# A change to a kernel

A Trainium2 kernel in raw Bass. Each change is traced through the code before it is run; then its result is given, and at the end why.

## The inputs

From the reference program:

~~~python
kernel_name = 'mk_gnn_preln_d4_gnn_r32_f04e7c'
~~~

The reference program's inputs, by name, type and shape:

~~~text
x: float32 [3125, 256]
src: int32 [50000]
dst: int32 [50000]
edge_attr_64: float32 [50000, 64]
edge_type_8: int32 [50000]
edge_weight: float32 [50000]
L0_gnn_weight: float32 [8, 256, 256]
L0_gnn_h_bias: float32 [256]
L0_gnn_loop_weight: float32 [256, 256]
L1_gnn_W1_self: float32 [256, 512]
L1_gnn_W1_neigh: float32 [256, 512]
L1_gnn_b1: float32 [512]
L1_gnn_W2_pool: float32 [512, 512]
L1_gnn_b2_pool: float32 [512]
L1_gnn_W2_self: float32 [512, 512]
L1_gnn_W2_neigh: float32 [512, 512]
L1_gnn_b2: float32 [512]
L1_gnn_W3_neigh: float32 [512, 512]
L1_gnn_b3: float32 [512]
L1_gnn_W4_self: float32 [512, 512]
L1_gnn_W4_neigh: float32 [512, 512]
L1_gnn_b4: float32 [512]
L1_gnn_W_fc: float32 [512, 256]
L1_gnn_b_fc: float32 [256]
L2_gnn_weight: float32 [256, 256]
L3_gnn_weight: float32 [320, 256]
L3_gnn_bias: float32 [256]
~~~

## The kernel

This version passes the check below. Parts that the changes do not touch are left out, as marked.

~~~python
from contextlib import ExitStack
import numpy as np
import concourse.bass as bass
from concourse import mybir
F32 = mybir.dt.float32
BF16 = mybir.dt.bfloat16
I32 = mybir.dt.int32
ALU = mybir.AluOpType
ACT = mybir.ActivationFunctionType
P = 128
UN = 5
def build_gnn(nc, x_in, src_in, dst_in, attr_in, type_in, weight_in,
# ... lines 13 to 15 left out
    N, D = x_in.shape
    (E,) = src_in.shape
    R = w0_in.shape[0]
    HID = w1s_in.shape[1]
    DE = attr_in.shape[1]
    T = 5 * (-(-N // (P * 5)))
    NP = T * P
# ... lines 23 to 29 left out
    GB = 8
    ROUNDS = 2 * GB * (-(-(E // P + T) // (2 * GB)))
    RI = ROUNDS // (2 * GB)
    assert (T - UN) % 2 == 0
    assert NP <= TOP_DEG and TOPS <= P
# ... lines 35 to 38 left out
    HC = 40
    HS = EC // HC
    assert EC % HC == 0 and HS % 2 == 0
    ZROW = NP
    REC = 3 * SPW + 3
    SPILLS = T + -(-E // SPW)
    KD, KH = D // P, HID // P
    HALVES = [(0, (T + 1) // 2), ((T + 1) // 2, T)]
    HW = HALVES[0][1] * P
    GATHERED = (0, 2, 5)
# ... lines 49 to 55 stand in the diff
    with ExitStack() as ctx:
        def sb(name, shape, dt=F32):
            return ctx.enter_context(nc.sbuf_tensor(name, shape, dt))
        def sem(name):
            return ctx.enter_context(nc.semaphore(name))
        def sems(prefix, names):
            return {n: sem(f"{prefix}_{n}") for n in names.split()}
        def dram(name, shape, dt=F32):
            return nc.dram_tensor(name, shape, dt)
        edge_rec = dram("edge_rec", [(E + CAP) * 3], I32)
        key_dram = dram("key_dram", [NP])
        node_rec = dram("node_rec", [NP, 3], I32)
        out_dram = dram("out_dram", [NP])
        table_x = dram("table_x", [NP, D])
        table0 = dram("table0", [NP + 1, R * D])
        table_h = dram("table_h", [NP + 1, D])
        table_hp = dram("table_hp", [NP + 1, HID])
        table_y = dram("table_y", [NP + 1, HID])
        table_g = dram("table_g", [NP + 1, D])
        table_2 = dram("table_2", [NP + 1, D])
        table_3 = dram("table_3", [NP + 1, D])
# ... lines 77 to 82 stand in the diff
        G = sb("G", [P, GB, HID])
        attr_sum = sb("attr_sum", [P, T, DE])
        idx = sb("idx", [P, 2, RC], I32)
        wt = sb("wt", [P, RC])
        round_tile = sb("round_tile", [1, RC], I32)
        wreg = sb("wreg", [P, 3 * KH * HID])
        tile_in = sb("tile_in", [P, 2, HID])
        tile_T = sb("tile_T", [P, 2, HID])
        stats = sb("stats", [P, T, 6])
        mv = sb("mv", [P, T, 2])
# ... lines 93 to 99 left out
        node_of = sb("node_of", [P, T], I32)
# ... lines 101 to 152 left out
        acc256 = acc[:, 0:T * D].rearrange("p (t f) -> p t f", t=T)
        POOL_AT = [*range(3 * UN, 5 * UN), *range(2 * UN), 13, 14, 10, 11, 12]
        assert HID == 2 * D and TI == 5
        Hflat = H[:, :, :].rearrange("p t f -> p (t f)")
# ... lines 157 to 165 left out
        UPPER = T * D
# ... lines 167 to 177 left out
        key_row = acc[:, 11 * EC:11 * EC + NP]
        cmp_out = acc[:, 11 * EC + NP:11 * EC + 2 * NP]
        after_keys = 11 * EC + 2 * NP
# ... lines 181 to 184 left out
        flat_in, flat_row, flat_row0 = [acc[:, 11 * EC + NP + k * UN * CAP:11 * EC + NP + (k + 1) * UN * CAP]
# ... lines 186 to 192 left out
        adj_in = [Gb[:, b * HW:(b + 1) * HW] for b in range(NB)]
# ... lines 194 to 197 left out
        adj_tile = [wreg_b[:, 2 * LO + 2 * HI:2 * LO + 2 * HI + NP].rearrange("p (h c) -> p h c", c=P),
                    acc[:, UPPER:UPPER + NP // 2].bitcast(BF16).rearrange("p (h c) -> p h c", c=P)]
# ... lines 200 to 207 left out
        def rows_of(n, some):
            return H[:, some, D:2 * D] if n == "3b" else H[:, some, 0:D]
        part1 = H[:, :, D:2 * D].bitcast(BF16)
        part2 = acc[:, UPPER:UPPER + UPPER // 2].bitcast(BF16).rearrange("p (t f) -> p t f", t=T)
        three = acc[:, 0:3 * UPPER // 2].bitcast(BF16).rearrange("p (k t f) -> p k t f", k=3, t=T)
        def part(n, k, some):
            if n in ("3a", "3b"):
                return three[:, k, some, :]
            return part2[:, some, :] if k == 1 else part1[:, some, (k // 2) * D:(k // 2 + 1) * D]
        def rest(n, i):
            at = (9600 if n in ("3a", "3b") else UPPER + UPPER // 2) + (i % 2) * UN * D
            return acc[:, at:at + UN * D].rearrange("p (t f) -> p t f", t=UN)
        def dense_out(t):
            j = t - HALVES[1][0] if t >= HALVES[1][0] else t
# ... lines 222 to 225 left out
            return Hflat[:, a:a + KH * HID].rearrange("p (k n) -> p k n", k=KH)
        f_left, f_leftT, f_F, f_M, f_S = [fold_buf(i) for i in range(5)]
        f_row = Hflat[0:1, KH * D + 5 * KH * HID:KH * D + 5 * KH * HID + 2 * HID].rearrange("p (a n) -> p a n", a=2)
        f_bias = tile_in[:, :, :].rearrange("p s f -> p (s f)").rearrange("p (a k n) -> p a k n", a=2, k=KH)
        f_bcol = stats[:, 0:4, 0:4]
        ld = sems("ld", "edges x zero_x w0 loopw zero keys nodes x2 l3 slots_out slots")
        pr = sems("pr", "const hot hist sums carry key turned pos placed nodes norm x flat out_counts out_stored out_in norm_in")
        win_in = [sem(f"win_in{i}") for i in range(TI)]
        spb = sems("spb", "run dve window stored")
        ea = sems("ea", "in0 in1 step sum dve load window")
        fo = sems("fo", "turned lhs done out left right bias bcol")
        made = "in turned lhs mm"
# ... lines 238 to 243 stand in the diff
             "t3": sems("t3", "kept"), "ro": sems("ro", "turned lhs mm made out")}
        SENDERS = "thp tv t2 ro".split()
        sent = [sem(f"sent{u}") for u in range(UN)]
        gather_in = [[sem(f"gather_in{h}_{u}") for u in range(GB)] for h in range(2)]
        rows_in = [sem(f"rows_in{h}") for h in range(2)]
        acc_done = sem("acc_done")
        sp_row_in = sem("sp_row_in")
        SPL = [{**sems(f"spl{n}", "dve load"), "row": sp_row_in} for n in range(7)]
        dve_chain = sem("dve_chain")
        act_chain = sem("act_chain")
        ln_var = sem("ln_var")
        ln_std = sem("ln_std")
        ln_ready = sem("ln_ready")
        whole = sem("whole")
        PER_PASS = GB + ROUNDS
# ... lines 259 to 278 left out
        class Chain:
            def __init__(self, eng, s):
                self.eng, self.sem, self.base, self.n = eng, s, 0, 0
            def __call__(self, ins):
                ins.then_inc(self.sem, 1)
                self.n += 1
            def sync(self):
                self.eng.wait_ge(self.sem, self.base + self.n)
# ... lines 287 to 331 left out
        def slot_sent(eng, ph, i, u):
            if not (isinstance(i, int) and i == 0):
                eng.wait_ge(sent[u], 16 * (SENDERS.index(ph) * TI + i))
        def lag(u):
            return 1 if u == 0 else 2
        def first_round(n):
            return GATHERED.index(n) * PER_PASS + GB
        def block_free(eng, k):
            if k % T == T - 1:
                eng.wait_ge(ds["mm"], k // BLOCKS * T + HALVES[k % BLOCKS // T][1])
            else:
                eng.wait_ge(ds["used"], k // T * (T - 1) + k % T + 1)
        def turning_bank(t):
            return ps_T[0] if t > HALF_T and (t - HALF_T) % 2 else ps_o[4]
        def product_bank(t):
            return ps_T[1] if t > HALF_T and (t - HALF_T) % 2 else ps_m
# ... lines 348 to 351 left out
        def _(sp):
            for a, v in enumerate((dst_in, src_in, type_in)):
                sp.dma_start(edge_i[:, a, :], v.rearrange("(p c) -> p c", p=EP)).then_inc(ld["edges"], 16)
            sp.dma_start(edge_i[:, 3, :].bitcast(F32), weight_in.rearrange("(p c) -> p c", p=EP))\
                .then_inc(ld["edges"], 16)
            FT = N // P
            sp.dma_start(x[:, 0:FT, :], x_in[0:FT * P, :].rearrange("(t p) f -> p t f", p=P)).then_inc(ld["x"], 16)
            sp.wait_ge(ld["zero_x"], 1)
            sp.dma_start(x[0:N - FT * P, FT, :], x_in[FT * P:N, :]).then_inc(ld["x"], 16)
            for r in range(R):
                sp.dma_start(w0[:, :, r * D:(r + 1) * D], w0_in[r].rearrange("(k p) n -> p k n", p=P))\
                    .then_inc(ld["w0"], 16)
            sp.dma_start(loopw, loop_in.rearrange("(k p) n -> p k n", p=P)).then_inc(ld["w0"], 16)
            sp.dma_start(biasA[:, 0:D], b0_in.rearrange("(a n) -> a n", a=1).to_broadcast([P, D]))\
                .then_inc(ld["w0"], 16)
            sp.wait_ge(pr["const"], 8)
            for table, width in ((table0, R * D), (table_h, D), (table_hp, HID), (table_y, HID),
                                 (table_g, D), (table_2, D), (table_3, D)):
                sp.dma_start(table[NP:NP + 1, :], zeros[0:1, 0:width]).then_inc(ld["zero"], 16)
            sp.dma_start(edge_rec[3 * E:3 * (E + CAP)].rearrange("(a n) -> a n", a=1),
                         zeros[0:1, 0:3 * CAP].bitcast(I32)).then_inc(ld["zero"], 16)
            sp.wait_ge(pr["hot"], 3)
            sp.dma_start(edge_rec[0:3 * E].rearrange("(p c) -> p c", p=EP), edge3.bitcast(I32)).then_inc(ld["zero"], 16)
            sp.wait_ge(pr["key"], 1)
            sp.dma_start(key_dram[:].rearrange("(h l) -> h l", l=P), hist[:, 4, :]).then_inc(ld["keys"], 16)
            sp.wait_ge(ld["keys"], 16)
            sp.dma_start(key_row, key_dram[:].rearrange("(a n) -> a n", a=1).to_broadcast([P, NP]))\
                .then_inc(ld["keys"], 16)
            sp.wait_ge(pr["placed"], 16 * T)
            sp.dma_start(recs[:, :, :], node_rec[:, :].rearrange("(t p) c -> p t c", p=P)).then_inc(ld["nodes"], 16)
            sp.dma_start(first_recs[:, :, :], node_rec[:, :].rearrange("(t p) c -> p t c", p=P)[0:1, :, :].to_broadcast([P, T, 3]))\
                .then_inc(ld["nodes"], 16)
            sp.dma_start(top_recs[:, :, :], node_rec[0:TOPS, :].rearrange("(a t) c -> a t c", a=1).to_broadcast([P, TOPS, 3]))\
                .then_inc(ld["nodes"], 16)
            def row_numbers(n):
                kind = 1 if n == 0 else 0
                g = GATHERED.index(n)
                def body(i):
                    for h in range(2):
                        for u in range(GB):
                            w(sp, gather_in[h][u], (g * RI + i) * 16)
# ... lines 393 to 398 stand in the diff
                row_numbers(n)
# ... lines 400 to 405 stand in the diff
                    sp.dma_start(wl3[:, 0:KD, :], wl3_in[0:D, :].rearrange("(k p) n -> p k n", p=P)).then_inc(ld["l3"], 16)
# ... lines 407 to 412 stand in the diff
            po.iota(iota_i[:, :], pattern=[[1, P]], base=0, channel_multiplier=0).then_inc(pr["const"], 1)
            po.iota(part_i[:, :], pattern=[[0, 1]], base=0, channel_multiplier=1).then_inc(pr["const"], 1)
            po.memset(ident[:, :], 0.0).then_inc(pr["const"], 1)
            po.memset(zeros, 0.0).then_inc(pr["const"], 1)
            po.memset(ones_row[:, :], 1.0).then_inc(pr["const"], 1)
            po.memset(upper, 1.0).then_inc(pr["const"], 1)
            po.wait_ge(pr["const"], 6)
            po.affine_select(out=ident[:, :], in_=ident[:, :], compare_op=ALU.not_equal, fill=1.0,
                             base=0, pattern=[[-1, P]], channel_multiplier=1).then_inc(pr["const"], 1)
            po.affine_select(out=upper, in_=upper, compare_op=ALU.is_gt, fill=0.0,
                             base=0, pattern=[[1, T]], channel_multiplier=-1).then_inc(pr["const"], 1)
            po.wait_ge(pr["pos"], 1)
            for t in range(T):
                po.indirect_dma_start(out=node_rec[:, :], out_offset=bass.IndirectOffsetOnAxis(ap=pos_i[:, t:t + 1], axis=0),
                                      in_=node_rec_s[:, t, :], in_offset=None).then_inc(pr["placed"], 16)
# ... lines 428 to 431 left out
            for t in range(T):
                po.indirect_dma_start(out=win[:, t, :], out_offset=None, in_=rec_row,
                                      in_offset=bass.IndirectOffsetOnAxis(ap=win_at[:, t:t + 1], axis=1))\
                    .then_inc(win_in[t // UN], 16)
            for t in range(T):
                po.wait_ge(L["t0"]["kept"], t + 1)
                po.indirect_dma_start(out=table_x[:, :], out_offset=bass.IndirectOffsetOnAxis(ap=pos_i[:, t:t + 1], axis=0),
                                      in_=x[:, t, :], in_offset=None).then_inc(pr["x"], 16)
            po.wait_ge(pr["flat"], TI)
            q_total = po.value_load(small_i[0:1, 3, 0:1], min_val=0, max_val=SPILLS)
            with po.If(q_total):
                with po.Fori(0, T) as t:
                    n = po.value_load(small_i[0:1, 1, bass.ds(t, 1)], min_val=0, max_val=SPILLS)
                    first = po.value_load(small_i[0:1, 2, bass.ds(t, 1)], min_val=0, max_val=SPILLS)
                    with po.If(n):
                        with po.Fori(0, n) as j:
                            q = nc.s_assert_within(po.snap(first + j), 0, SPILLS - 1, skip_runtime_bounds_check_because="the windows counted by this program are below their bound")
                            po.wait_ge(spb["dve"], 1 + SPB_PER * q + SPB_AT)
                            apart(po)
                            po.indirect_dma_start(out=sp_win[:, :], out_offset=None, in_=rec_row,
                                                  in_offset=bass.IndirectOffsetOnAxis(ap=sp_at[:, :], axis=1))\
                                .then_inc(spb["window"], 16)
                            po.wait_ge(spb["dve"], 1 + SPB_PER * q + SPB_PER)
# ... lines 455 to 478 stand in the diff
            def spilled_rows(n, table, width):
                S = SPL[n]
                with po.If(q_total):
                    if n in PASS:
                        k = (1, 4, 6).index(n)
                        if n == 1:
                            po.wait_ge(ds["out"], (PASS[n] + 1) * T)
                        else:
                            po.wait_ge(ds["rows"], k * T)
                        for t in range(T):
                            po.indirect_dma_start(out=table, out_offset=bass.IndirectOffsetOnAxis(ap=node_of[:, t:t + 1], axis=0),
                                                  in_=H[:, t, 0:D], in_offset=None).then_inc(ds["sent"], 16)
                        po.wait_ge(ds["sent"], 16 * T * (k + 1))
                    with po.Fori(0, q_total) as q:
                        po.wait_ge(S["dve"], q * (2 * SPW) + 1)
                        po.dma_start(sp_rec[:, :], spill[bass.ds(q, 1), :, :].rearrange("q p c -> p (q c)"))\
                            .then_inc(S["load"], 16)
                        with po.Fori(0, SPW) as j:
                            po.wait_ge(S["dve"], (q * SPW + j) * 2 + 2)
                            apart(po)
                            po.indirect_dma_start(out=sp_row[:, 0:width], out_offset=None, in_=table,
                                                  in_offset=bass.IndirectOffsetOnAxis(ap=sp_idx[:, :], axis=0))\
# ... lines 501 to 504 left out
            def gathers(n, table, width):
                g = GATHERED.index(n)
                def body(i):
                    for h in range(2):
                        po.wait_ge(rows_in[h], (g * RI + i + 1) * 16)
                        for u in range(GB):
                            if width == HID or isinstance(i, int) and i == 0:
                                po.wait_ge(acc_done, g * PER_PASS + i * 2 * GB + h * GB + u + 1 if width == HID
                                           else g * PER_PASS + (GB if h else u + 1))
                            else:
                                po.wait_ge(acc_done, g * PER_PASS + (i - 1) * 2 * GB + h * GB + u + 1 + GB)
                            apart(po)
                            po.indirect_dma_start(out=gathered(width, h, u), out_offset=None, in_=table,
                                                  in_offset=bass.IndirectOffsetOnAxis(ap=slot_idx[:, h, u:u + 1], axis=0))\
                                .then_inc(gather_in[h][u], 16)
                loop(po, RI, body)
                spilled_rows(n, table, width)
            def spill_attributes():
                with po.If(q_total):
                    with po.Fori(0, q_total) as q:
                        po.wait_ge(ea["dve"], q * EA_PER + 1)
                        po.dma_start(sp_rec[:, :], spill[bass.ds(q, 1), :, :].rearrange("q p c -> p (q c)"))\
# ... lines 527 to 529 left out
                        po.indirect_dma_start(out=sp_attr, out_offset=None, in_=attr_row,
                                              in_offset=bass.IndirectOffsetOnAxis(ap=sp_at[:, :], axis=1))\
                            .then_inc(ea["window"], 16)
            po.wait_ge(L["t0"]["sent0"], 16 * (UN + (T - UN) // 2))
            po.wait_ge(L["t0"]["sent1"], 16 * ((T - UN) // 2))
            gathers(0, table0[:, :].rearrange("n (r f) -> (n r) f", r=R), D)
            def out_degrees(tiles):
                for t in tiles:
                    po.indirect_dma_start(out=outdeg[:, t:t + 1], out_offset=None, in_=out_dram[:].rearrange("(n a) -> n a", a=1),
                                          in_offset=bass.IndirectOffsetOnAxis(ap=node_of[:, t:t + 1], axis=0))\
                        .then_inc(pr["out_in"], 16)
            def attributes(t):
                if t:
                    po.wait_ge(ea["sum"], max(t - 1, 1))
# ... lines 544 to 590 stand in the diff
            def roots(n):
                act.wait_ge(ln_var, n + 1)
                act.activation(std[:, :], std[:, :], ACT.Sqrt).then_inc(ln_std, 1)
            def tile_turned(i, u, per=1):
                T_, s = i * UN + u, u % 2
                w(act, S["mm"], (T_ + 1 - lag(u)) * per)
                act.wait_ge(S["turned"], T_ + 1)
                act.activation(tile_T[:, s, :], ps_T[s][:, :], ACT.Copy).then_inc(S["lhs"], 1)
            def folded_in(n, tile):
                if n in PASS:
                    act.wait_ge(ds["out"], PASS[n] * T + tile + 1)
                    return
                last = act.value_load(ends[0:1, bass.ds(tile, 1)], min_val=1, max_val=ROUNDS)
                act.wait_ge(acc_done, first_round(n) + last)
# ... lines 605 to 609 left out
            S = L["t0"]
            act.wait_ge(ln_ready, 1)
            def go_in(t, s, ago=2):
                w(act, S["turned"], t + 1 - ago)
                apart(act)
                act.activation(tile_in[:, s, 0:D], x[:, t, :], ACT.Relu, bias=nmr[:, bass.ds(t, 1)],
                               scale=rstd[:, bass.ds(t, 1)]).then_inc(S["in"], 1)
# ... lines 617 to 620 left out
            def rows_out(t, s, used):
                w(act, S[f"sent{s}"], used * 16)
# ... lines 623 to 630 left out
                act.dma_start(table0[bass.ds(t * P, P), :], stage[:, s, :]).then_inc(S[f"sent{s}"], 16)
# ... lines 632 to 654 left out
            for j, (t, half, window) in enumerate(STEPS):
# ... lines 656 to 666 left out
                if half:
                    hb = 0 if t < HALVES[0][1] else 1
                    at = (t - HALVES[hb][0]) * P
                    act.wait_ge(ab["copied"], done)
                    act.dma_start(adj[hb][:, at:at + P].rearrange("(h l) c -> l h c", l=P), adj_tile[b])\
# ... lines 672 to 675 left out
            for a, v in enumerate((b1_in, b2_in, b3_in, b4_in)):
                act.dma_start(f_bcol[:, a, :], v.rearrange("(k p) -> p k", p=P), allow_slow_non_contiguous=True).then_inc(fo["bias"], 16)
            act.dma_start(f_row[0:1, 0, 0:D], bfc_in.rearrange("(a n) -> a n", a=1)).then_inc(fo["bias"], 16)
            act.dma_start(f_row[0:1, 1, :], bp_in.rearrange("(a n) -> a n", a=1)).then_inc(fo["bias"], 16)
            turned, done = 0, 0
            for n, (v, outs) in enumerate(FOLD):
                rows = v.shape[0]
                if n:
                    act.wait_ge(fo["turned"], turned)
                act.dma_start(f_left[:, 0:rows // P, :], v.rearrange("(m p) k -> p m k", p=P)).then_inc(fo["left"], 16)
                for k in range(KH):
# ... lines 687 to 689 left out
                    act.activation(f_leftT[:, k, 0:rows], ps_T[k % 2][:, 0:rows], ACT.Copy).then_inc(fo["lhs"], 1)
                    turned += 1
                for (_, dest, lo, width) in outs:
                    for m in range(rows // P):
# ... lines 694 to 696 left out
                if n in FOLD_BIAS:
# ... lines 698 to 700 left out
                    act.wait_ge(fo["bias"], 16 * 6)
                    for a, b in enumerate(pair):
# ... lines 703 to 713 left out
            S = L["tm"]
            act.wait_ge(ln_ready, 2)
            def rows_h(i):
                for u in range(UN):
                    T_ = i * UN + u
                    act.activation(H[:, T_, 0:D], x[:, T_, :], ACT.Relu, bias=nmr[:, T_:T_ + 1],
                                   scale=rstd[:, T_:T_ + 1]).then_inc(S["kept"], 1)
            def split(n, ready):
                d = PASS[n] * TI
                def second(i):
                    act.wait_ge(ds["rest"], d + i + 1)
                    act.activation(part(n, 1, slice(i * UN, (i + 1) * UN)), rest(n, i), ACT.Copy).then_inc(ds["part2"], 1)
                for i in range(TI):
                    ready(i)
                    some = slice(i * UN, (i + 1) * UN)
                    act.activation(part(n, 0, some), rows_of(n, some), ACT.Copy).then_inc(ds["part1"], 1)
# ... lines 730 to 732 left out
            def rows_h_kept(i):
                rows_h(i)
                act.wait_ge(L["tm"]["kept"], (i + 1) * UN)
            split(1, rows_h_kept)
            S = L["thp"]
            spilled(1)
            def pool_in(t):
                folded_in(1, t)
                w(act, S["turned"], t - 1)
                act.activation(tile_in[:, t % 2, 0:D], acc256[:, t, :], ACT.Identity, scale=rdeg[:, t:t + 1])\
                    .then_inc(S["in"], 1)
            def pool_turned(t):
                act.wait_ge(S["turned"], t + 1)
                act.activation(H[:, t, :], ps_T[t % 2][:, :], ACT.Copy).then_inc(S["lhs"], 1)
# ... lines 747 to 758 left out
            S = L["tv"]
            spilled(2)
            def max_tile(i, u):
# ... lines 762 to 769 left out
                act.activation(H[:, T_, :], ps_o[u][:, :], ACT.Copy).then_inc(S["out"], 1)
            loop(act, TI, with_next(max_tile))
            act.wait_ge(L["tv"]["out"], T)
            split("3b", lambda i: None)
            act.wait_ge(ds["mm"], T * (PASS["3b"] + 1))
            split("3a", lambda i: None)
            act.wait_ge(ds["mm"], T * (PASS["3a"] + 1))
            split(4, lambda i: act.wait_ge(ds["rows"], (i + 1) * UN))
            S = L["t2"]
            def evacuated2(t):
                act.wait_ge(S["mm"], t + 1)
                act.wait_ge(ln_ready, 3 + t)
                act.activation(H[:, t, 0:D], product_bank(t)[:, 0:D], ACT.Identity, scale=rstd[:, t:t + 1])\
                    .then_inc(S["out"], 1)
            for t in range(T):
# ... lines 785 to 789 left out
                if t not in (0, HALF_T):
                    evacuated2(t - 1)
                if t in (HALF_T - 1, T - 1):
# ... lines 793 to 796 left out
            def tile3(i, u):
                S = L["t2"]
                T_, s = i * UN + u, u % 2
                at = bass.ds(T_, 1)
                folded_in(5, T_)
                act.activation(tile_in[:, s, 0:D], acc256[:, T_, :], ACT.Relu).then_inc(S["in"], 1)
# ... lines 803 to 810 left out
                act.activation(tile_in[:, s, D:2 * D], x[:, T_, :], ACT.Square, bias=neg_mean[:, at],
                               accum_out=squares[:, at]).then_inc(S["moments"], 1)
                S = L["t3"]
                act.activation(acc256[:, T_, :], x[:, T_, :], ACT.Relu, bias=neg_mean[:, bass.ds(T_, 1)]).then_inc(S["kept"], 1)
            loop(act, TI, with_next(tile3))
            roots(2 + T)
            split(6, lambda i: act.wait_ge(ds["rows"], T + (i + 1) * UN))
            S = L["ro"]
# ... lines 819 to 824 left out
        def _(pe):
            pe.wait_ge(pr["const"], 8)
            def turn(S, T_, s, widths, n_in=1):
                pe.wait_ge(S["in"], (T_ + 1) * n_in)
                for k, width in enumerate(widths):
# ... lines 830 to 837 left out
            S = L["t0"]
# ... lines 839 to 865 left out
            for a, row in enumerate((0, 3, 4)):
# ... lines 867 to 900 left out
            for n, (v, outs) in enumerate(FOLD):
                rows = v.shape[0]
                pe.wait_ge(fo["left"], 16 * (n + 1))
                for k in range(KH):
                    if turned >= 2:
                        pe.wait_ge(fo["lhs"], turned - 1)
                    for m in range(rows // P):
# ... lines 908 to 911 left out
                for (right, _, _, width) in outs:
# ... lines 913 to 916 left out
                    for m in range(rows // P):
# ... lines 918 to 948 left out
            def pool():
                S = L["thp"]
                def turn_next(t):
# ... lines 952 to 954 left out
                    for k in range(KH):
                        of = H[:, t, k * P:(k + 1) * P] if k < KD else tile_in[:, s, (k - KD) * P:(k - KD + 1) * P]
# ... lines 957 to 959 left out
                pe.wait_ge(ds["bias"], 1)
                for t in range(T):
# ... lines 962 to 967 left out
                    for k in range(KH):
                        mm = pe.matmul(bank[:, :], H[:, t, k * P:(k + 1) * P], w_hp[:, k, :], start=False, stop=k == KH - 1)
                    mm.then_inc(S["mm"], 1)
                pe.wait_ge(S["out"], T)
            def pooled_and_y():
                S = L["tv"]
                def tile(i, u):
# ... lines 975 to 977 left out
                    for k in range(KH):
                        pe.matmul(ps_o[u][:, :], H[:, T_, k * P:(k + 1) * P], w_y[:, k, :], start=False, stop=False)
# ... lines 980 to 988 left out
            def product(ph, widths, weights, wide, lhs_per=1, n_in=1, row=None, add=None, free="out", ahead=True):
                S = L[ph]
# ... lines 991 to 993 left out
                def multiply(i, u):
# ... lines 995 to 997 left out
                    for k, width in enumerate(widths):
# ... lines 999 to 1014 left out
            def after_dense(S, d, turn_tile, multiply_tile):
                def turned(t):
                    if t == 0:
                        pe.wait_ge(ds["out"], d * T + HALF_T)
                    if t > HALF_T:
                        pe.wait_ge(ds["out"], d * T + HALF_T + 2)
                    turn_tile(t, turning_bank(t), t if t <= HALF_T else t - 1).then_inc(S["turned"], 1)
                def multiplied(t):
                    if t > HALF_T:
                        pe.wait_ge(ds["out"], d * T + HALF_T + 4)
                    multiply_tile(t, product_bank(t), t if t <= HALF_T else t - 1).then_inc(S["mm"], 1)
                def after(s):
                    if s is None:
                        for t in range(HALF_T, T):
                            turned(t)
                            if t > HALF_T:
                                multiplied(t - 1)
                        multiplied(T - 1)
                    else:
                        if 3 <= s < 3 + HALF_T:
                            turned(s - 3)
                        if 4 <= s < 4 + HALF_T:
                            multiplied(s - 4)
                return after
            def dense(n, after=None):
                d = PASS[n]
                for hb, (a, z) in enumerate(HALVES):
                    for s in range(T):
# ... lines 1043 to 1049 stand in the diff
                            for m in range(3):
                                mm = pe.matmul(dense_out(t), adj_in[k % NB][:, (t - a) * P:(t - a + 1) * P], part(n, m, s),
                                               start=s == 0 and m == 0 and (t - a) % 2 == 0, stop=s == T - 1 and m == 2,
                                               skip_group_check=True)
                            if s == T - 1:
                                mm.then_inc(ds["mm"], 1)
                        if s < T - 1:
                            mm.then_inc(ds["used"], 1)
                        if after and hb:
                            after(s)
                if after:
                    after(None)
                pe.wait_ge(ds["out"], (d + 1) * T)
            pe.wait_ge(fo["out"], out_n)
            dense(1)
            pool()
            pooled_and_y()
            dense("3b")
            dense("3a")
            pe.wait_ge(ld["l3"], 64)
            def turn2(t, bank, free):
                S = L["t2"]
# ... lines 1072 to 1076 left out
            def multiply2(t, bank, free):
                S = L["t2"]
# ... lines 1079 to 1083 left out
            dense(4, after_dense(L["t2"], PASS[4], turn2, multiply2))
            pe.wait_ge(L["t2"]["out"], T)
            def add_to_x(i, u):
                S = L["t2"]
# ... lines 1088 to 1092 left out
            def turn6(t, bank, free):
                S = L["ro"]
                pe.wait_ge(ds["out"], PASS[6] * T + t + 1)
                w(pe, S["lhs"], 2 * free)
                for k in range(KD):
                    pe.transpose(bank[:, k * P:(k + 1) * P], acc256[:, t, k * P:(k + 1) * P], ident[:, :])
                return pe.transpose(bank[0:DE, D:D + P], attr_sum[:, t, :], ident[:, :])
            def multiply6(t, bank, free):
                S = L["ro"]
                pe.wait_ge(S["lhs"], 2 * (t + 1))
                w(pe, S["made"], free)
                for k, wide in enumerate([P] * KD + [DE]):
# ... lines 1105 to 1107 left out
            dense(6, after_dense(L["ro"], PASS[6], turn6, multiply6))
        @block.vector
        def _(ve):
# ... lines 1111 to 1159 left out
            def hot(a, step, s):
                at = bass.ds(step * HC, HC)
# ... lines 1162 to 1200 left out
            ch(ve.tensor_copy(node_of[:, :], recs[:, :, 0]))
# ... lines 1202 to 1227 left out
            def flatten(i):
                ve.wait_ge(win_in[i], 16 * UN)
                some = bass.ds(i * UN, UN)
# ... lines 1231 to 1242 left out
                for u in range(UN):
                    t = i * UN + u
                    off = ve.value_load(small_i[0:1, 0, bass.ds(t, 1)], min_val=0, max_val=ROUNDS)
                    at = bass.ds(off, CAP)
# ... lines 1247 to 1250 left out
                    ch(ve.tensor_copy(round_tile[0:1, at], sp_tile[0:1, bass.ds(t, 1)].to_broadcast([1, CAP])))
# ... lines 1252 to 1258 left out
            with ve.If(q_total):
                with ve.Fori(0, T) as t:
                    run = Chain(ve, spb["run"])
                    run.base = t * 2
                    run(ve.tensor_scalar(sp_run[:, 0:1], startf[:, bass.ds(t, 1)], caps[:, bass.ds(t, 1)], None, ALU.add))
                    run.link(ve.tensor_scalar(sp_run[:, 1:2], degf[:, bass.ds(t, 1)], caps[:, bass.ds(t, 1)], None, ALU.subtract))
                    apart(ve)
                    n = ve.value_load(small_i[0:1, 1, bass.ds(t, 1)], min_val=0, max_val=SPILLS)
                    first = ve.value_load(small_i[0:1, 2, bass.ds(t, 1)], min_val=0, max_val=SPILLS)
                    with ve.If(n):
                        with ve.Fori(0, n) as j:
                            q = nc.s_assert_within(ve.snap(first + j), 0, SPILLS - 1, skip_runtime_bounds_check_because="the windows counted by this program are below their bound")
# ... lines 1271 to 1285 left out
                            sc(ve.tensor_copy(sp_rec[:, 3 * SPW:3 * SPW + 1], sp_tile[:, bass.ds(t, 1)]))
# ... lines 1287 to 1315 left out
            def spilled_rows(n, wide, kind, view):
                S = SPL[n]
                ve.memset(next(marks), 0.0).then_inc(S["dve"], 1)
                with ve.If(q_total):
                    with ve.Fori(0, q_total) as q:
# ... lines 1321 to 1324 left out
                        with ve.Fori(0, SPW) as j:
                            m = q * SPW + j
                            ve.wait_ge(S["dve"], m * 2 + 1)
                            ve.tensor_copy(sp_idx[:, :], sp_rec[:, bass.ds(j + at, 1)]).then_inc(S["dve"], 1)
                            ve.wait_ge(S["row"], j * 16 + 16)
                            fold_in(view, t, sp_row[:, 0:wide], sp_rec[:, bass.ds(j + 2 * SPW, 1)].bitcast(F32), kind)\
# ... lines 1331 to 1333 left out
            def rounds(n, wide, kind, beside=None, turns=0, between=None):
                g = GATHERED.index(n)
                view = acc256 if wide == D else acc512
                piece = T * wide // GB
                for k in range(GB):
                    ve.memset(acc[:, k * piece:(k + 1) * piece], 0.0).then_inc(acc_done, 1)
                def body(i):
                    for h in range(2):
                        first = i * 2 * GB + h * GB
                        _, tiles = nc.values_load_multi_w_load_instructions(
                            round_tile[0:1, bass.ds(first, GB)], engines=[ve.engine], min_val=0, max_val=T - 1,
                            skip_runtime_bounds_check_because="the numbers of tiles, written by this program")
                        for u in range(GB):
                            ve.wait_ge(gather_in[h][u], (g * RI + i + 1) * 16)
                            ve.wait_ge(acc_done, first_round(n) + first + u)
                            fold_in(view, tiles[u], gathered(wide, h, u), wt[:, bass.ds(first + u, 1)], kind).then_inc(acc_done, 1)
                for i in range(turns):
                    beside(i)
# ... lines 1352 to 1355 left out
                ve.wait_ge(acc_done, (g + 1) * PER_PASS)
                spilled_rows(n, wide, kind, view)
            def split(n):
                d = PASS[n] * TI
                def third(i):
                    ve.wait_ge(ds["part2"], d + i + 1)
                    ve.tensor_tensor(part(n, 2, slice(i * UN, (i + 1) * UN)), rest(n, i),
                                     part(n, 1, slice(i * UN, (i + 1) * UN)), ALU.subtract).then_inc(ds["part3"], 1)
                for i in range(TI):
                    some = slice(i * UN, (i + 1) * UN)
                    ve.wait_ge(ds["part1"], d + i + 1)
                    if i > 1:
                        ve.wait_ge(ds["part3"], d + i - 1)
                    ve.tensor_tensor(rest(n, i), rows_of(n, some), part(n, 0, some), ALU.subtract).then_inc(ds["rest"], 1)
# ... lines 1370 to 1372 left out
            def collect(n, each=None, late=False):
                d = PASS[n] * T
                for t in range(T):
                    a, z = HALVES[t >= HALF_T]
# ... lines 1377 to 1382 left out
                    elif n == 6:
                        ve.tensor_tensor(acc256[:, t, :], dense_out(t), acc256[:, t, :], ALU.add).then_inc(ds["out"], 1)
                    else:
                        ve.tensor_copy(acc256[:, t, :], dense_out(t)).then_inc(ds["out"], 1)
                    if each and n == "3b":
                        if t == HALF_T - 1:
                            for j in range(HALF_T):
                                each(j)
                    elif each and t == HALF_T - 1:
                        for j in range(HALF_T):
                            each(j)
                    elif each and t >= HALF_T and not late:
                        each(t)
                if late:
                    for t in range(HALF_T, T):
                        each(t)
                ve.wait_ge(ds["out"], d + T)
            def slot_numbers():
                ve.wait_ge(ld["slots"], 64)
                ve.wait_ge(L["t0"]["mm"], 5 * T)
# ... lines 1403 to 1435 left out
            def attributes(t):
                wide = SLOTS if t else CAP
                st = Chain(ve, ea["step"])
                st.base = t * 3
                st.link(ve.tensor_scalar(mask[:, 0, 0:wide], iota_f[:, 0:wide], attr_lo[:, t:t + 1], None, ALU.is_ge))
                st.link(ve.scalar_tensor_tensor(out=mask[:, 1, 0:wide], in0=iota_f[:, 0:wide], scalar=attr_hi[:, t:t + 1],
                                                in1=mask[:, 0, 0:wide], op0=ALU.is_lt, op1=ALU.mult))
                ve.wait_ge(ea[f"in{t % 2}"], 16 * (t // 2 + 1))
                av = attr_win(t).rearrange("p (j f) -> p j f", f=DE)
                st.link(ve.tensor_tensor(av, av, bc(mask[:, 1:2, 0:wide].rearrange("p a j -> p (a j)"), DE), ALU.mult))
                ve.tensor_reduce(attr_sum[:, t, :], attr_win(t).rearrange("p (j f) -> p f j", f=DE),
                                 mybir.AxisListType.X, ALU.add).then_inc(ea["sum"], 1)
# ... lines 1448 to 1476 left out
            for a, row in enumerate((biasB, biasC)):
                rows = slice(0, 65)
                high = tile_T[rows, 0, 0:HID // 2].bitcast(BF16)
                left = tile_in[rows, 0, :]
                ch.link(ve.tensor_copy(high, row[rows, :]))
                ch(ve.tensor_copy(bias_parts[0:1, a, :], high[0:1, :]))
                ch.link(ve.tensor_tensor(left, row[rows, :], high, ALU.subtract))
# ... lines 1484 to 1487 left out
            ve.memset(next(marks), 0.0).then_inc(ds["bias"], 1)
            collect(1)
            spilled_rows(1, D, "sum", acc256)
            for u in range(UN):
                ve.wait_ge(sent[u], 16 * TI * (SENDERS.index("thp") + 1))
            rounds(2, HID, "max")
            ve.wait_ge(L["tv"]["in"], T)
            ch.link(ve.tensor_tensor(x[:, :, :], x[:, :, :], biasA[:, 0:D].unsqueeze(1).to_broadcast([P, T, D]), ALU.add))
            split("3b")
            for u in range(UN):
                ve.wait_ge(sent[u], 16 * TI * (SENDERS.index("tv") + 1))
            collect("3b", lambda t: attributes(t - 1) if t else None)
            split("3a")
            for t in range(T // 2, T):
                attributes(t)
            collect("3a")
            spilled_rows(3, HID, "sum", H)
            for i in range(TI):
                some = slice(i * UN, (i + 1) * UN)
                ch.link(ve.tensor_tensor(H[:, some, 0:D], H[:, some, 0:D], bc(rdeg1[:, some], D), ALU.mult))
                ch.link(ve.tensor_tensor(x[:, some, :], x[:, some, :], H[:, some, 0:D], ALU.add))
                for t in range(i * UN, (i + 1) * UN):
                    ve.scalar_tensor_tensor(out=H[:, t, 0:D], in0=H[:, t, D:2 * D], scalar=rdeg1[:, t:t + 1],
                                            in1=biasA[:, D:2 * D], op0=ALU.mult, op1=ALU.add).then_inc(ds["rows"], 1)
            ch.link(ve.memset(acc[:, 0:T * D], 0.0))
            split(4)
            spilled_rows(4, D, "sum", acc256)
            for t in range(T):
                ch(ve.scalar_tensor_tensor(out=x[:, t, :], in0=acc256[:, t, :], scalar=rdeg[:, t:t + 1], in1=x[:, t, :],
# ... lines 1517 to 1521 left out
            def tile2(t):
                S = L["t2"]
                ve.wait_ge(ds["out"], PASS[4] * T + t + 1)
# ... lines 1525 to 1530 left out
                if t not in (0, HALF_T):
                    reciprocal2(t - 1)
                if t in (HALF_T - 1, T - 1):
                    reciprocal2(t)
            collect(4, tile2)
            def rows3():
                ve.wait_ge(L["t3"]["kept"], T)
# ... lines 1538 to 1541 left out
                for t in range(T):
                    ve.tensor_scalar(H[:, t, 0:D], acc256[:, t, :], rstd[:, t:t + 1], None, ALU.mult).then_inc(ds["rows"], 1)
                ve.wait_ge(ds["rows"], 2 * T)
# ... lines 1545 to 1554 left out
            spilled_rows(6, D, "sum", acc256)
# ... lines 1556 to 1584 left out
~~~

## The check

Each version is built for the chip and then run in the instruction-level simulator with its race detector on. The run must end, and the outputs must be finite and agree with the reference within bounds. A version can fail by a data race, a semaphore race, a deadlock, NaN or inf, wrong values, a read of memory that it has not written, or a refusal by the build. The simulator fills memory that was never written with NaN and refuses most reads of bytes that still belong to an earlier tile.

## Change 1, to the kernel above

~~~diff
--- before.py
+++ after.py
@@ -49,7 +49,6 @@
     PASS = {1: 0, "3b": 1, "3a": 2, 4: 3, 6: 4}
     BLOCKS = 2 * T
     NB = 4
-    LATE = 8
     HALF_T = HALVES[0][1]
     EPS = 1e-5
     HALF = float(np.float32(0.5) ** np.float32(0.5))
@@ -77,6 +76,7 @@
         spill = dram("spill", [SPILLS, P, REC], I32)
         slots_dram = dram("slots_dram", [P, WINDOWS * SLOTS], I32)
         adj = [dram(f"adj{h}", [NP, (b - a) * P], BF16) for h, (a, b) in enumerate(HALVES)]
+        adj_ranked = [dram(f"adj_ranked{h}", [NP, (b - a) * P], BF16) for h, (a, b) in enumerate(HALVES)]
         x = sb("x", [P, T, D])
         acc = sb("acc", [P, T * HID])
         H = sb("H", [P, T, HID])
@@ -238,6 +238,7 @@
         ab = sems("ab", "hot mm copied stored0 stored1")
         ds = sems("ds", "bias part1 rest part2 part3 used mm out rows sent")
         block_in = [sem(f"block_in{b}") for b in range(NB)]
+        ranked = [sem(f"ranked{b}") for b in range(NB)]
         L = {"t0": sems("t0", f"{made} out kept sent0 sent1"), "tm": sems("tm", "kept"),
              "thp": sems("thp", f"{made} out"), "tv": sems("tv", f"{made} out"),
              "t2": sems("t2", f"in added moments centred turned lhs mm out"),
@@ -393,6 +394,22 @@
                         sp.dma_start(slot_idx[:, h, :], idx[:, kind, bass.ds(i * 2 * GB + h * GB, GB)])\
                             .then_inc(rows_in[h], 16)
                 loop(sp, RI, body)
+            def rank_blocks():
+                for k in range(BLOCKS):
+                    a, z = HALVES[k // T]
+                    sp.wait_ge(block_in[k % NB], 16 * (k // NB + 1))
+                    sp.dma_start(adj_ranked[k // T][k % T * P:(k % T + 1) * P, :], adj_in[k % NB][:, 0:(z - a) * P])\
+                        .then_inc(ranked[k % NB], 16)
+            def adj_blocks(n):
+                for b in range(NB):
+                    sp.wait_ge(ranked[b], 16 * len(range(b, BLOCKS, NB)))
+                sp.wait_ge(acc_done, (3 if n == 6 else 2) * PER_PASS)
+                for hb, (a, z) in enumerate(HALVES):
+                    for t in range(T):
+                        k = PASS[n] * BLOCKS + hb * T + t
+                        block_free(sp, k - NB)
+                        sp.dma_start(adj_in[k % NB][:, 0:(z - a) * P], adj_ranked[hb][t * P:(t + 1) * P, :])\
+                            .then_inc(ranked[k % NB], 16)
             sp.wait_ge(pr["flat"], TI)
             sp.dma_start(slots_dram[:, :], slots).then_inc(ld["slots_out"], 16)
             for n in GATHERED:
@@ -400,6 +417,7 @@
                 if n == 0:
                     sp.wait_ge(pr["out_counts"], 1)
                     sp.dma_start(out_dram[:].rearrange("(h l) -> h l", l=P), src_counts).then_inc(pr["out_stored"], 16)
+                    rank_blocks()
                 if n == 2:
                     sp.wait_ge(L["thp"]["mm"], T)
                     sp.dma_start(wl2[:, :, :], wl2_in.rearrange("(k p) n -> p k n", p=P)).then_inc(ld["l3"], 16)
@@ -407,6 +425,9 @@
                     sp.dma_start(wl3[0:DE, KD, :], wl3_in[D:D + DE, :]).then_inc(ld["l3"], 16)
                     sp.dma_start(biasC[:, 0:D], bl3_in.rearrange("(a n) -> a n", a=1).to_broadcast([P, D]))\
                         .then_inc(ld["l3"], 16)
+                    for later in ("3b", "3a", 4):
+                        adj_blocks(later)
+            adj_blocks(6)
         @block.gpsimd
         def _(po):
             po.memset(x[:, T - 1, :], 0.0).then_inc(ld["zero_x"], 1)
@@ -455,24 +476,19 @@
                             po.dma_start(spill[bass.ds(q, 1), :, :].rearrange("q p c -> p (q c)"), sp_rec[:, :])\
                                 .then_inc(spb["stored"], 16)
                             po.wait_ge(spb["stored"], q * 16 + 16)
-            def scatter_tile(ph, table, t, rows, **bound):
-                po.wait_ge(L[ph]["out"], t + 1)
-                po.indirect_dma_start(out=table, out_offset=bass.IndirectOffsetOnAxis(ap=node_of[:, t:t + 1], axis=0),
-                                      in_=rows, in_offset=None, **bound).then_inc(sent[t % UN], 16)
-            def scattered(ph):
+            def scatter(ph, table, rows, **bound):
+                for t in range(T):
+                    po.wait_ge(L[ph]["out"], t + 1)
+                    po.indirect_dma_start(out=table, out_offset=bass.IndirectOffsetOnAxis(ap=node_of[:, t:t + 1], axis=0),
+                                          in_=rows(t), in_offset=None, **bound).then_inc(sent[t % UN], 16)
                 for u in range(UN):
                     po.wait_ge(sent[u], 16 * TI * (SENDERS.index(ph) + 1))
-            def scatter(ph, table, rows, each=None):
-                for t in range(T):
-                    if each:
-                        each(t)
-                    scatter_tile(ph, table, t, rows(t))
-                scattered(ph)
-            def adj_block(d, hb, t):
-                k = d * BLOCKS + hb * T + t
+            def adj_block(hb, t):
+                k = hb * T + t
                 a, z = HALVES[hb]
                 if k >= NB:
                     block_free(po, k - NB)
+                    po.wait_ge(ranked[k % NB], 16 * (k // NB))
                 po.indirect_dma_start(out=adj_in[k % NB][:, 0:(z - a) * P], out_offset=None, in_=adj[hb][:, :],
                                       in_offset=bass.IndirectOffsetOnAxis(ap=node_of[:, t:t + 1], axis=0))\
                     .then_inc(block_in[k % NB], 16)
@@ -544,47 +560,30 @@
                 po.indirect_dma_start(out=attr_win(t), out_offset=None, in_=attr_row,
                                       in_offset=bass.IndirectOffsetOnAxis(ap=attr_at[:, t:t + 1], axis=1))\
                     .then_inc(ea[f"in{t % 2}"], 16)
-            def dense(n, after=None, beside=None):
-                for hb in range(2):
-                    for t in range(T):
-                        adj_block(PASS[n], hb, t)
-                        if beside:
-                            beside(hb, t)
-                        if after and hb and 0 <= t - LATE < HALF_T:
-                            after(t - LATE)
-                if after:
-                    for t in range(HALF_T, T):
-                        after(t)
             po.wait_ge(pr["out_stored"], 16)
             out_degrees(range(2 * T // 3))
             po.wait_ge(ab["stored0"], 16 * ((T + 1) // 2))
             po.wait_ge(ab["stored1"], 16 * (T // 2))
             po.wait_ge(acc_done, PER_PASS)
-            dense(1)
+            for hb in range(2):
+                for t in range(T):
+                    adj_block(hb, t)
             spilled_rows(1, table_h[:, :], D)
             scatter("thp", table_hp[:, :], lambda t: acc512[:, POOL_AT[t], :])
             gathers(2, table_hp[:, :], HID)
             po.wait_ge(acc_done, 2 * PER_PASS)
-            scatter("tv", table_y[:, :], lambda t: H[:, t, :], lambda t: adj_block(PASS["3b"], 0, t))
+            scatter("tv", table_y[:, :], lambda t: H[:, t, :])
             for t in range(T):
-                adj_block(PASS["3b"], 1, t)
-                if t % 2:
-                    attributes(t // 2)
-            def attributes_beside(hb, t):
-                if hb == 0 and (t % 2 or t == T - 1):
-                    attributes(T // 2 + t // 2)
-            dense("3a", beside=attributes_beside)
+                attributes(t)
             spilled_rows(3, table_y[:, :], HID)
             spilled_rows(4, table_g[:, :], D)
-            dense(4, lambda t: scatter_tile("t2", table_2[:, :], t, H[:, t, 0:D]))
+            scatter("t2", table_2[:, :], lambda t: H[:, t, 0:D])
             out_degrees(range(2 * T // 3, T))
-            scattered("t2")
             gathers(5, table_2[:, :], D)
             spill_attributes()
             po.wait_ge(acc_done, 3 * PER_PASS)
             spilled_rows(6, table_3[:, :], D)
-            dense(6, lambda t: scatter_tile("ro", out, t, acc256[:, t, :], bounds_check=N - 1, oob_is_err=False))
-            scattered("ro")
+            scatter("ro", out, lambda t: acc256[:, t, :], bounds_check=N - 1, oob_is_err=False)
         @block.scalar
         def _(act):
             ch = Chain(act, act_chain)
@@ -1043,7 +1042,7 @@
                         k = d * BLOCKS + hb * T + s
                         if hb == 0 and s % UN == 0:
                             pe.wait_ge(ds["part3"], d * TI + s // UN + 1)
-                        pe.wait_ge(block_in[k % NB], 16 * (k // NB + 1))
+                        pe.wait_ge((block_in if k < BLOCKS else ranked)[k % NB], 16 * (k // NB + 1))
                         for t in range(a, z):
                             if s == 0 and hb and (t - a) % 2 == 0:
                                 pe.wait_ge(ds["out"], d * T + min(t - a + 2, HALVES[0][1]))
~~~

### Trace

1. Hunks in order.
- `LATE` is removed.
- DRAM pair `adj_ranked0/1` is added, `[NP, (b-a)*P]` BF16.
- Four semaphores `ranked[b]` are added.
- SP gains `rank_blocks` (SBUF `adj_in` to `adj_ranked`) and `adj_blocks` (back to `adj_in`).
- SP calls `rank_blocks()` after `row_numbers(0)`, `adj_blocks` for "3b", "3a" and 4 after `row_numbers(2)`, and `adj_blocks(6)` last.
- GpSimd keeps block gathers for pass 1 only, with a new wait on `ranked`. `scatter` becomes one loop. `attributes(t)` runs in one row after the "tv" scatter.
- PE waits on `ranked` from k = 50 on.

2. Numbers. `TI == 5` gives T = 25, so BLOCKS = 50 and HALVES = (0,13), (13,25). HW = 13*128 = 1664 BF16. The four `adj_in` blocks cover 6656 BF16, or 13312 bytes, from `Gb`, the BF16 name used for `G`. The definition of `Gb` is left out.

3. Do the `ranked` counts join across passes? Copies k = 0..49 give 13, 13, 12, 12 increments of 16 on slots 0..3. `adj_blocks` waits `16 * len(range(b, BLOCKS, NB))`, the same four values. Block k = 50 is slot 2 and raises 12 to 13; PE waits 16*(50//4+1) = 16*13. Block k = 52 on slot 0 raises 13 to 14; PE waits 16*14. The last, k = 249 on slot 1, gives 63 = 249//4+1. The counts agree.

4. Pass-1 ring. Block k = 4 waits `block_free(po, 0)`, then `ranked[0] >= 16*1`, which is copy 0. Block 49 waits `ranked[1] >= 16*12`, copies 1, 5, ..., 45. Copy k waits for `block_in` of gather k. Both readers of a slot finish before its next gather. Two increments of one `ranked` semaphore are never in flight together, since copy k+4 needs gather k+4, which needs copy k. No semaphore race here.

5. Shapes. `adj_ranked[k // T][k % T * P:...]` has 128 rows and width (z-a)*P: 1664 for half 0, 1536 for half 1, equal to the SBUF slice. Every row block 0..24 is written before it is loaded. `adj_blocks` waits for full completion first, so the DRAM read after write is closed.

6. Can SP block the others? `rank_blocks` holds SP until gather 49. Before it, SP has issued the `out_stored` DMA that GpSimd waits for. Gathers 0..49 need PE's `used`, which rests on ACT and VectorE splits, and none of the printed waits there needs a later SP transfer. Then `row_numbers(2)` feeds `gathers(2)`; `acc_done` reaches 2*PER_PASS, and `adj_blocks("3b")` follows. The `l3` loads precede it, so PE's `ld["l3"]` wait of 64 is met. `row_numbers(5)` comes after the last pass-4 block, and GpSimd wants those rows only after the t2 scatter. No cycle appears.

7. Later slot reuse. k = 50 calls `block_free(sp, 46)`: `used >= 24+22` = 46 of 48. k = 53 waits `mm >= 25`. `gathers(5)` follows all t2 outputs, which follow pass 4's products, so PE has finished with those blocks. `adj_blocks(6)` waits `acc_done >= 3 * PER_PASS`. These reuses are ordered.

8. Attributes now start earlier. `attributes(t)` waits `ea["sum"] >= max(t - 1, 1)`, so two windows are live as before. Formerly window 12 went with block 101, whose `block_free(97)` precedes split "3a", so meeting that split is not new. Window 0 now comes directly after the tv scatter; the place of `attr_win` is left out, so no fault can be claimed. Spill row storage beside the SP loads is undecided for the same reason.

9. Who waits for copies 46, 47, 48 and 49 before `G` is reused? In pass 1 GpSimd's final ring waits cover copies 42..45 only. Next it runs `spilled_rows(1)`, the thp scatter (waits on `out` and `sent`), then `gathers(2)`, whose waits are `rows_in[h]` and `acc_done`. SP issues copy 49 and goes straight to `row_numbers(2)`, which waits `gather_in` from the earlier pass. Its `slot_idx` DMA raises `rows_in`. No printed wait here names `ranked`. The first wait on those final counts is in `adj_blocks("3b")`, after `row_numbers(2)` and on SP.

10. Does `gathers(2)` write the same bytes? For width HID, the wait is `g*PER_PASS + i*2*GB + h*GB + u + 1`; fold r raises `acc_done` to g*PER_PASS+GB+r+1. Gather r thus waits for fold r-8: a ring of eight rows of 512 floats, exactly `G [P, GB, HID]`. Blocks 46..49 occupy slots 2, 3, 0, 1, all in the first 3328 floats of G, which are gather rows u = 0..6. The definition of `gathered` is left out, but the wait and the size point here.

11. Could another chain order it? PE's `used` and `mm` prove that PE read the blocks, and `block_in` proves that the gathers landed. Neither covers SP's DMA read. The SP queue carries copy 49 before the `slot_idx` load. The Trainium skill's DMA page states that completion is not FIFO per issuing engine, and names the completion semaphore as the ordering an author has. The same page says that within one queue of one SDMA engine a later completed descriptor implies that earlier ones have finished reading. Both transfers have 128 partitions, so silicon may well be safe. A detector that counts only semaphore edges still sees a DMA read of G and a later DMA write of G with no edge. In time they lie far apart (the whole thp phase), so values would stay right.

12. Remaining places. The merged `scatter` keeps the `out` waits and the closing `sent` waits. SP loads and stores between SBUF and DRAM without a cast are legal. Four more semaphores are not counted here against the 256 on the core, of which some are reserved.

13. Weighing. Counts, shapes and progress hold. The one open access is the read of `adj_in` by the last four ranking copies against the first writes of `gathers(2)`, with only SP queue order between them. It is present on every schedule as a missing edge, though it might be forgiven if queue order counts for reads. The forecast is a data race reported on G at the start of the second gather pass.

Verdict before the run: it fails with a data race (chance of passing: 42 in 100).

### Result

The version passed the check. It also gave the right result on a Trainium2 chip.

## Why change 1 passed

A near version failed with a semaphore race:

~~~text
SemaphoreRace: Pool (I-1453) waits for semaphore $158 ds_ranked >= 16, which can be met by SP (I-138) (incremented it to 16) and also by SP (I-144) (incremented it to 64): on hardware the wait may pass after either.
~~~

From that version to this one:

~~~diff
--- before.py
+++ after.py
@@ -237,6 +237,7 @@
         made = "in turned lhs mm"
         ab = sems("ab", "hot mm copied stored0 stored1")
-        ds = sems("ds", "ranked bias part1 rest part2 part3 used mm out rows sent")
+        ds = sems("ds", "bias part1 rest part2 part3 used mm out rows sent")
         block_in = [sem(f"block_in{b}") for b in range(NB)]
+        ranked = [sem(f"ranked{b}") for b in range(NB)]
         L = {"t0": sems("t0", f"{made} out kept sent0 sent1"), "tm": sems("tm", "kept"),
              "thp": sems("thp", f"{made} out"), "tv": sems("tv", f"{made} out"),
@@ -399,7 +400,9 @@
                     sp.wait_ge(block_in[k % NB], 16 * (k // NB + 1))
                     sp.dma_start(adj_ranked[k // T][k % T * P:(k % T + 1) * P, :], adj_in[k % NB][:, 0:(z - a) * P])\
-                        .then_inc(ds["ranked"], 16)
+                        .then_inc(ranked[k % NB], 16)
             def adj_blocks(n):
-                sp.wait_ge(ds["ranked"], 16 * BLOCKS)
+                for b in range(NB):
+                    sp.wait_ge(ranked[b], 16 * len(range(b, BLOCKS, NB)))
+                sp.wait_ge(acc_done, (3 if n == 6 else 2) * PER_PASS)
                 for hb, (a, z) in enumerate(HALVES):
                     for t in range(T):
@@ -407,5 +410,5 @@
                         block_free(sp, k - NB)
                         sp.dma_start(adj_in[k % NB][:, 0:(z - a) * P], adj_ranked[hb][t * P:(t + 1) * P, :])\
-                            .then_inc(block_in[k % NB], 16)
+                            .then_inc(ranked[k % NB], 16)
             sp.wait_ge(pr["flat"], TI)
             sp.dma_start(slots_dram[:, :], slots).then_inc(ld["slots_out"], 16)
@@ -486,5 +489,5 @@
                 if k >= NB:
                     block_free(po, k - NB)
-                    po.wait_ge(ds["ranked"], 16 * (k - NB + 1))
+                    po.wait_ge(ranked[k % NB], 16 * (k // NB))
                 po.indirect_dma_start(out=adj_in[k % NB][:, 0:(z - a) * P], out_offset=None, in_=adj[hb][:, :],
                                       in_offset=bass.IndirectOffsetOnAxis(ap=node_of[:, t:t + 1], axis=0))\
@@ -1040,5 +1043,5 @@
                         if hb == 0 and s % UN == 0:
                             pe.wait_ge(ds["part3"], d * TI + s // UN + 1)
-                        pe.wait_ge(block_in[k % NB], 16 * (k // NB + 1))
+                        pe.wait_ge((block_in if k < BLOCKS else ranked)[k % NB], 16 * (k // NB + 1))
                         for t in range(a, z):
                             if s == 0 and hb and (t - a) % 2 == 0:
~~~

The near version's single counter is the place that broke. There all 50 copies raised `ds["ranked"]`, and `adj_block` waited `16 * (k - NB + 1)`. For k = 4 that is 16, meant for copy 0. Copies 0 to 3 need only their own gathers, so four could be in flight. The message names the wait `ds_ranked >= 16` and two SP increments that can meet it, one reaching 16 and one reaching 64, the fourth increment. Likely these belong to copies 0 and 3. The DMA page gives the rule: DMAs in flight together must not share a semaphore whose partial count is waited on.

Now `.then_inc(ranked[k % NB], 16)` and `po.wait_ge(ranked[k % NB], 16 * (k // NB))` keep one copy in flight per semaphore: copy k+4 needs gather k+4, which waits for copy k.

The next risk is reuse of G by `gathers(2)`. Its `po.wait_ge(rows_in[h], ...)` needs `slot_idx` loads that SP issues after copy 49. Both transfers start from a 128-row outer dimension, so likely run on the same engines of SP's queue, where a completed later descriptor means earlier ones have finished reading. That this is what the checker credits is likely, not shown. In the other direction, `sp.wait_ge(acc_done, (3 if n == 6 else 2) * PER_PASS)` holds the pass "3b" loads until the folds of G end.

The trace in hindsight. Step 13 went wrong, on a premise from step 11: "A detector that counts only semaphore edges still sees a DMA read of G and a later DMA write of G with no edge." How the detector treats an SP read followed by an SP transfer whose semaphore is awaited was assumed. Step 11 had already stated the facts that likely decide it: the same queue, 128 partitions on both sides, and earlier reads finished once a later descriptor completes. The printed `slot_idx` load with `.then_inc(rows_in[h], 16)`, together with the Pool wait on `rows_in[h]`, makes the path that step 9 set aside because it does not name `ranked`. "Present on every schedule as a missing edge" was therefore unsupported.

Step 7 is incomplete: it names the `acc_done` wait as an ordering only for `adj_blocks(6)`, and step 6 names the count `2*PER_PASS` only for progress. The first call, for "3b", also needs that wait at `2 * PER_PASS` against the G rows of `gathers(2)`.

Recounted, the figures hold: 13, 13, 12, 12 copies; waits of 46 and 25; final ring waits covering copies 42 to 45. Steps 3 and 4 correctly close the near version's fault.

To carry over. When a ring of DMAs moves to another queue, give each slot in flight its own semaphore and check that its next increment needs the previous one to have been awaited. Before calling a buffer's reuse unordered, ask whether a later awaited transfer on the same queue and the same engines already shows that the earlier read has finished.
